# Layer 1 FFN weight quantisation: abs-sums and rounding moved to the Vector engine, in four parts per weight

A Trainium2 kernel in raw Bass, reviewed for correctness before it was run.

## The reference

~~~python
import numpy as np
import jax
import jax.numpy as jnp
def _softmax(x, axis=-1):
    return jax.nn.softmax(x, axis=axis)
def _gelu(x):
    return jax.nn.gelu(x, approximate=True)
def _silu(x):
    return jax.nn.silu(x)
def _sigmoid(x):
    return jax.nn.sigmoid(x)
def _layernorm(x, axis=-1, eps=1e-05):
    m = jnp.mean(x, axis=axis, keepdims=True)
    v = jnp.var(x, axis=axis, keepdims=True)
    return (x - m) / jnp.sqrt(v + eps)
def _scatter_add(tgt, idx, src, axis=0):
    return tgt.at[idx].add(src)
def _segment_sum(src, seg, n):
    return jax.ops.segment_sum(src, seg, n)
kernel_name = 'mk_xattn_ffn_d2_seqx_r4_5a370c'
def setup_inputs(seed: int=0):
    np.random.seed(seed)
    _w = jnp.asarray
    def _rec_inputs():
        import jax
        import jax.numpy as jnp
        _rk = jax.random.key(seed)
        x = -0.0003929 + 0.9999 * jax.random.normal(jax.random.fold_in(_rk, 1), (32, 128, 256), jnp.float32)
        _lenS = 128 - jax.random.randint(jax.random.fold_in(_rk, 7), (32,), 0, max(1, 128 // 4) + 1, jnp.int32)
        _lenS2 = 128 - jax.random.randint(jax.random.fold_in(_rk, 8), (32,), 0, max(1, 128 // 4) + 1, jnp.int32)
        _ctx_1024P = jax.random.normal(jax.random.fold_in(_rk, 11), (32, 16, 256), jnp.float32)
        _ctx_1024c = jax.random.dirichlet(jax.random.fold_in(_rk, 511), 0.3 * jnp.ones((16,), jnp.float32), (32, 128))
        _ctx_1024t = jnp.einsum('bsk,bkd->bsd', _ctx_1024c, _ctx_1024P)
        _ctx_1024t = _ctx_1024t * jax.lax.rsqrt(jnp.mean(jnp.square(_ctx_1024t)) + 1e-12) * 0.953939
        ctx_1024 = 2.81802e-05 + 1.00001 * (_ctx_1024t + 0.3 * jax.random.normal(jax.random.fold_in(_rk, 611), (32, 128, 256), jnp.float32))
        _validS = jnp.arange(128)[None, :] < _lenS[:, None]
        _validS2 = jnp.arange(128)[None, :] < _lenS2[:, None]
        _causal = jnp.tril(jnp.ones((128, 128), dtype=bool))
        mask_BxS_bk1 = jnp.broadcast_to(_validS[:, :], (32, 128))
        return (x, ctx_1024, mask_BxS_bk1)
    x, ctx_1024, mask_BxS_bk1 = _rec_inputs()
    def _L0_xattn_setup():
        import jax, jax.numpy as jnp
        import numpy as np
        B, L, D = (4, 1024, 256)
        key = jax.random.key(seed)
        k1, k2 = jax.random.split(key)
        Q = jax.random.normal(k1, (B, L, D), dtype=jnp.float32)
        K = jax.random.normal(k2, (B, L, D), dtype=jnp.float32)
        return {'Q': Q, 'K': K}
    _L0_xattn_all = _L0_xattn_setup()
    _L0_xattn_in = {k: v for k, v in _L0_xattn_all.items() if k in ()}
    del _L0_xattn_all
    def _L0_ffn_setup():
        import jax, jax.numpy as jnp
        import numpy as np
        TOP_K = 2
        key = jax.random.key(seed)
        k1, k2, k3, k4 = jax.random.split(key, 4)
        B, T, D, H, E = (2, 512, 256, 512, 8)
        x = jax.random.normal(k1, (B, T, D), dtype=jnp.float32)
        w12 = jax.random.normal(k2, (E, 2 * H, D), dtype=jnp.float32) * D ** (-0.5)
        w3 = jax.random.normal(k3, (E, D, H), dtype=jnp.float32) * H ** (-0.5)
        gate_w = jax.random.normal(k4, (E, D), dtype=jnp.float32) * D ** (-0.5)
        return {'x': x, 'w12': w12, 'w3': w3, 'gate_w': gate_w}
    _L0_ffn_all = _L0_ffn_setup()
    _L0_ffn_in = {k: v for k, v in _L0_ffn_all.items() if k in ('w12', 'w3', 'gate_w')}
    del _L0_ffn_all
    def _L1_xattn_setup():
        import jax, jax.numpy as jnp
        import numpy as np
        B, S, D = (16, 512, 256)
        NEG_BIG = 1000000000.0
        key0 = jax.random.key(seed)
        kq, kk, kv, km = jax.random.split(key0, 4)
        query = jax.random.normal(kq, (B, S, D), dtype=jnp.float32)
        key = jax.random.normal(kk, (B, S, D), dtype=jnp.float32)
        value = jax.random.normal(kv, (B, S, D), dtype=jnp.float32)
        mask = jax.random.randint(km, (B, S), 0, 2).astype(jnp.bool_)
        return {'query': query, 'key': key, 'value': value, 'mask': mask}
    _L1_xattn_all = _L1_xattn_setup()
    _L1_xattn_in = {k: v for k, v in _L1_xattn_all.items() if k in ()}
    del _L1_xattn_all
    def _L1_ffn_setup():
        import jax, jax.numpy as jnp
        import numpy as np
        EPS = 1e-05
        def rmsnorm(x):
            var = jnp.mean(jnp.square(x), axis=-1, keepdims=True)
            return x * jax.lax.rsqrt(var + 1e-06)
        def activation_quant(x):
            scale = 127.0 / jnp.clip(jnp.max(jnp.abs(x), axis=-1, keepdims=True), EPS, None)
            return jnp.clip(jnp.round(x * scale), -128, 127) / scale
        def weight_quant(w):
            scale = 1.0 / jnp.clip(jnp.mean(jnp.abs(w)), EPS, None)
            return jnp.clip(jnp.round(w * scale), -1, 1) / scale
        def bitlinear(x, w, b):
            xn = rmsnorm(x)
            xq = xn + jax.lax.stop_gradient(activation_quant(xn) - xn)
            wq = w + jax.lax.stop_gradient(weight_quant(w) - w)
            return jnp.einsum('bsi,oi->bso', xq, wq) + b
        key = jax.random.key(seed)
        k1, k2, k3 = jax.random.split(key, 3)
        B, S, D, H = (4, 512, 256, 1024)
        x = jax.random.normal(k1, (B, S, D), dtype=jnp.float32)
        w1 = jax.random.normal(k2, (H, D), dtype=jnp.float32) * D ** (-0.5)
        b1 = jnp.zeros((H,), dtype=jnp.float32)
        w2 = jax.random.normal(k3, (D, H), dtype=jnp.float32) * H ** (-0.5)
        b2 = jnp.zeros((D,), dtype=jnp.float32)
        return {'x': x, 'w1': w1, 'b1': b1, 'w2': w2, 'b2': b2}
    _L1_ffn_all = _L1_ffn_setup()
    _L1_ffn_in = {k: v for k, v in _L1_ffn_all.items() if k in ('w1', 'b1', 'w2', 'b2')}
    del _L1_ffn_all
    return {'x': x, 'ctx_1024': ctx_1024, 'mask_BxS_bk1': mask_BxS_bk1, 'L0_ffn_w12': _L0_ffn_in['w12'], 'L0_ffn_w3': _L0_ffn_in['w3'], 'L0_ffn_gate_w': _L0_ffn_in['gate_w'], 'L1_ffn_w1': _L1_ffn_in['w1'], 'L1_ffn_b1': _L1_ffn_in['b1'], 'L1_ffn_w2': _L1_ffn_in['w2'], 'L1_ffn_b2': _L1_ffn_in['b2']}
def reference(x, ctx_1024, mask_BxS_bk1, L0_ffn_w12, L0_ffn_w3, L0_ffn_gate_w, L1_ffn_w1, L1_ffn_b1, L1_ffn_w2, L1_ffn_b2):
    import jax
    import jax.numpy as jnp
    def _L0_xattn_ref(Q, K):
        import jax, jax.numpy as jnp
        import numpy as np
        B, L, D = (4, 1024, 256)
        scores = jnp.einsum('btd,bsd->bts', K, K)
        Lq = Q.shape[1]
        mask = jnp.tril(jnp.ones((Lq, Lq), dtype=scores.dtype))
        scores = scores * mask[None, :, :]
        Q_proj = jnp.einsum('bts,bsd->btd', scores, Q)
        return Q + Q_proj
    def _L0_ffn_ref(x, w12, w3, gate_w):
        import jax, jax.numpy as jnp
        import numpy as np
        TOP_K = 2
        E = gate_w.shape[0]
        H = w3.shape[-1]
        scores = jnp.einsum('btd,ed->bte', x, gate_w)
        topk_scores, topk_idx = jax.lax.top_k(scores, TOP_K)
        topk_probs = jax.nn.softmax(topk_scores, axis=-1)
        total_probs = jnp.sum(jax.nn.one_hot(topk_idx, E, dtype=topk_probs.dtype) * topk_probs[..., None], axis=-2)
        h12 = jnp.einsum('btd,ehd->bteh', x, w12)
        h1, h2 = (h12[..., :H], h12[..., H:])
        hidden = jax.nn.silu(h1) * h2
        expert_out = jnp.einsum('bteh,edh->bted', hidden, w3)
        y = jnp.sum(total_probs[..., None] * expert_out, axis=-2)
        return y
    def _L1_xattn_ref(query, key, value, mask):
        import jax, jax.numpy as jnp
        import numpy as np
        B, S, D = (16, 512, 256)
        NEG_BIG = 1000000000.0
        d = query.shape[-1]
        scale = 1.0 / jnp.sqrt(jnp.asarray(d, dtype=query.dtype))
        e = jnp.einsum('bid,bjd->bij', query, key) * scale
        m = mask.astype(query.dtype)[:, :, None]
        e = e - (1.0 - m) * NEG_BIG
        a = jax.nn.softmax(e, axis=-1)
        return jnp.einsum('bij,bjd->bid', a, value)
    def _L1_ffn_ref(x, w1, b1, w2, b2):
        import jax, jax.numpy as jnp
        import numpy as np
        EPS = 1e-05
        def rmsnorm(x):
            var = jnp.mean(jnp.square(x), axis=-1, keepdims=True)
            return x * jax.lax.rsqrt(var + 1e-06)
        def activation_quant(x):
            scale = 127.0 / jnp.clip(jnp.max(jnp.abs(x), axis=-1, keepdims=True), EPS, None)
            return jnp.clip(jnp.round(x * scale), -128, 127) / scale
        def weight_quant(w):
            scale = 1.0 / jnp.clip(jnp.mean(jnp.abs(w)), EPS, None)
            return jnp.clip(jnp.round(w * scale), -1, 1) / scale
        def bitlinear(x, w, b):
            xn = rmsnorm(x)
            xq = xn + jax.lax.stop_gradient(activation_quant(xn) - xn)
            wq = w + jax.lax.stop_gradient(weight_quant(w) - w)
            return jnp.einsum('bsi,oi->bso', xq, wq) + b
        h = bitlinear(x, w1, b1)
        h = jax.nn.gelu(h, approximate=False)
        return bitlinear(h, w2, b2)
    x = x + _L0_xattn_ref(_layernorm(x, axis=-1), ctx_1024)
    x = x + _L0_ffn_ref(_layernorm(x, axis=-1), L0_ffn_w12, L0_ffn_w3, L0_ffn_gate_w)
    x = x + _L1_xattn_ref(_layernorm(x, axis=-1), ctx_1024, ctx_1024, mask_BxS_bk1)
    x = x + _L1_ffn_ref(_layernorm(x, axis=-1), L1_ffn_w1, L1_ffn_b1, L1_ffn_w2, L1_ffn_b2)
    return x
_drawn_inputs = setup_inputs
def setup_inputs(seed=0):
    import zlib
    import numpy as np
    out = dict(_drawn_inputs(seed))
    spreads = {'L1_ffn_b1': (0.0, 2.0), 'L1_ffn_b2': (0.0, 2.0)}
    factors = {'L0_ffn_w12': 8.0,
     'L0_ffn_w3': 8.0,
     'L0_ffn_gate_w': 8.0,
     'L1_ffn_w1': 64.0,
     'L1_ffn_w2': 64.0}
    for name, (base, spread) in spreads.items():
        noise = np.random.default_rng([zlib.crc32(name.encode()), seed]).standard_normal(out[name].shape)
        drawn = base * np.exp(spread * noise) if base else spread * noise
        out[name] = jnp.asarray(drawn.astype(out[name].dtype))
    for name, factor in factors.items():
        out[name] = (out[name] * factor).astype(out[name].dtype)
    return out
~~~

## The kernel before

This version passed the check below.

Parts that the change does not touch are left out, as marked.

~~~python
from contextlib import ExitStack
from functools import partial
from itertools import islice
import concourse.bass as bass
from concourse import mybir
ALU = mybir.AluOpType
ACT = mybir.ActivationFunctionType
DT = mybir.dt
F32, F32R, F16, BF16 = DT.float32, DT.float32r, DT.float16, DT.bfloat16
I32, U32, U8 = DT.int32, DT.uint32, DT.uint8
AX_X = mybir.AxisListType.X
P = 128
T = 32
D = 256
DC = D // P
E = 8
H = 512
HC = H // P
F = 1024
FC = F // P
Q = 4
NQ = T // Q
R = 2 * Q
NR = T // R
NB = 2 * T + E - 1
REGION = T * P + P
SPARE = E * REGION
Z_ROWS = SPARE + (E - 1) * P
ZP = 14
HANDED = 8
ZW = 2 * D + 8
PAD = NB * P
TOKENS = PAD + 2 * T * P
SOON = 20
NB1 = 32
EARLY = 16
KEPT = 48
ROWS_AT, SUMS_AT, NORMS_AT = (56, 58, 63, 67), 54, 64
WEIGH = 8
ZB = 4
READ = 8
LN_EPS = 1e-5
RMS_EPS = 1e-6
QUANT_EPS = 1e-5
NEG_BIG = 1e9
Z_SCALE = 1024.0
ROUND = 1.5 * 2.0 ** 23
LOW_MID = 0x4600
ROUND_LOW = ROUND + LOW_MID
LOW_STEP = 256.0
LOW_OFFSET = 6.0
RSQRT_SEED = 0x5F3759DF
HUGE = 3e38
# ... lines 54 to 106 left out
VARIANCE_N = 8
RSQRT_N = 11
# ... lines 109 to 113 left out
def build(nc, x, turned, c_rows, c_turned, mask, w12, w3, gate, w1, b1, w2, b2, out):
    z_rows = nc.dram_tensor("z_rows", (Z_ROWS, ZW // 2), I32, kind="Internal").ap()
    token_rows = nc.dram_tensor("rows_of_tokens", (TOKENS, D), F32, kind="Internal").ap()
    b1_rows = nc.dram_tensor("b1_part_rows", (2, F), F32, kind="Internal").ap()
    whole = ExitStack()
    with whole:
        def sbw(name, shape, dt):
            return whole.enter_context(nc.sbuf_tensor(name, shape, dt))
        def sem(name):
            return whole.enter_context(nc.semaphore(name))
        PS = whole.enter_context(nc.psum_tensor("banks", [P, 8, 512], F32))
# ... lines 125 to 131 left out
        def sbm(name, shape, dt):
            return moe.enter_context(nc.sbuf_tensor(name, shape, dt))
# ... lines 134 to 170 left out
def layer0(nc, beside, sem, sbm, PS, X1, ident, ident16, rowmask, zp, W12, W3, blk_slot, blk_row,
# ... lines 172 to 191 left out
    with st:
        def sb(name, shape, dt=F32):
            return st.enter_context(nc.sbuf_tensor(name, shape, dt))
# ... lines 195 to 241 left out
        LG = sb("logits", [P, T, E])
# ... lines 243 to 276 left out
        SCALE = 13
        FIRST_LINKS, SECOND_LINKS = 17, 19
        SET_UP = 9
        NORM, LATE_NORM = 17, VARIANCE_N + RSQRT_N + 3
        PICK, PUT = 13, 7
        MADE = 18
        ORDERED, SPREAD1, TABLE1 = 16, 25, 29
        SPREAD2, TABLE2 = TABLE1 + 28, TABLE1 + 32
        TAILS = 16 * (E + 2)
# ... lines 286 to 303 left out
        ROUTES = ((0, 4), (4, 8), (8, 14), (14, 20), (20, 32))
        route_end = [t1 for t0, t1 in ROUTES]
        LAST = len(ROUTES) - 1
        SOON_ROUTES = route_end.index(SOON) + 1
# ... lines 308 to 313 left out
        SPARE_BANK = 5
        UP_BANKS = (1, 2, 3, 4, 0)
# ... lines 316 to 321 left out
        TOTAL_STEP = 25
        TABLE_STEP = 27
        LOWS = ((0, 0, 768), (0, 768, 1536), (0, 1536, 2048), (1, 0, 256), (1, 256, 1024))
        NLOW = len(LOWS)
        HIGHS = ((0, 0, 1024), (0, 1024, 2048), (1, 0, 1024))
# ... lines 327 to 332 left out
        RANK_AT, EXP_AT, PUT_AT, TABLE_AT, SPREAD_AT = 8, 9, 10, 13, 22
        MOVED = [32 * len(range(k, T, ZP)) for k in range(ZP)]
# ... lines 335 to 355 left out
        def sync(sp):
# ... lines 357 to 364 left out
            def load_w12(e):
                sp.dma_start(raw(0, slice(e, e + 1)), w12[:, e, :]).then_inc(w_in[e], 16)
            def load_w3(e):
                sp.dma_start(raw(1, slice(e, e + 1)), w3[:, e, :, :].rearrange("p c d -> p (c d)")).then_inc(w_in[e], 16)
            def lay_out(g0):
                sp.dma_start(by_token[:, 0, Q * g0:Q * g0 + Q, :], X1[:, Q * g0:Q * g0 + Q, :]).then_inc(rows_in[g0], 16)
# ... lines 371 to 436 left out
        def gpsimd(pool):
            pool.memset(ones[:, :], 1.0).then_inc(ones_made, 1)
            pool.memset(ident[:, :], 0.0).then_inc(ones_made, 1)
            pool.wait_ge(ones_made, 2)
# ... lines 441 to 445 left out
            pool.tensor_copy(ident16[:, :], ident[:, :]).then_inc(made, 1)
            pool.tensor_copy(ones16[:, :], ones[:, :]).then_inc(made, 1)
            pool.affine_select(out=lower16[:, :], in_=ones[:, :], compare_op=ALU.is_gt, fill=0.0,
                               base=0, pattern=[[1, P]], channel_multiplier=-1).then_inc(made, 1)
            def iota(ap, pattern, base):
                pool.iota(ap, pattern, base=base, channel_multiplier=0,
                          allow_small_or_imprecise_dtypes=True).then_inc(made, 1)
            iota(rev_e[:, :], [[-1, E]], E)
            iota(exp_e[:, :], [[1, 2 * E + 1]], 0)
# ... lines 455 to 460 left out
            pool.iota(own_j[:, :], [[0, 1]], base=0, channel_multiplier=1,
                      allow_small_or_imprecise_dtypes=True).then_inc(made, 1)
            pool.memset(nil[:, :], 0.0).then_inc(made, 1)
            pool.memset(told[:, :, 3], 0.0).then_inc(made, 1)
            pool.iota(told[:, :, 0], [[1, T]], base=PAD + T * P, channel_multiplier=T,
                      allow_small_or_imprecise_dtypes=True).then_inc(made, 1)
            pool.iota(spill[:, :], [[P, NB]], base=0, channel_multiplier=1,
                      allow_small_or_imprecise_dtypes=True).then_inc(made, 1)
            def scatter(t):
                pool.wait_ge(put, PUT * (route_of[t] + 1))
# ... lines 471 to 520 left out
        def scalar(act):
            a = nc.scalar
            def square(e, n, count):
                after(act, squared, count - 1)
                act.wait_ge(w_in[e], 32)
                at = slice(e, e + 1)
                a.activation(junk[:, count % 2, :], raw(0, at)[:, n * 2 * H:(n + 1) * 2 * H] if n < 2 else raw(1, at), ACT.Square, accum_out=ss[:, 3 * e + n:3 * e + n + 1]).then_inc(squared, 1)
            def high_w(k, kind):
                after(act, w_low, NLOW * k - (3, 0)[kind] if k else 0)
                a.activation(part(kind, to[k], 0), raw(kind, own_slot[k]), ACT.Copy,
                             scale=by_rank[:, 7 + kind, k:k + 1]).then_inc(w_high, 1)
            def high_part(k, n):
                kind, c0, c1 = HIGHS[n]
                after(act, w_low, NLOW * k - (3, 0)[kind])
                a.activation(part(kind, to[k], 0)[:, c0:c1], raw(kind, own_slot[k])[:, c0:c1], ACT.Copy,
                             scale=by_rank[:, 7 + kind, k:k + 1]).then_inc(w_high, 1)
            def make_y(t):
                after(act, qp_made, t - (Q - 1))
                act.wait_ge(norms_made, NORM * (batch_x[t] + 1))
                c = col_x[t]
                a.activation(y[:, t % Q, 0:D], x_row(t), ACT.Identity, scale=nsc[:, c:c + 1],
                             bias=nbi[:, c:c + 1]).then_inc(y_made, 1)
            def make_z(t):
                after(act, zl_made, t - 1)
                act.wait_ge(norms_made, normed(batch_z[t]))
                c = col_z[t]
                a.activation(z[:, t % 2, :], x_row(t), ACT.Identity, scale=nsc[:, c:c + 1],
                             bias=nbi[:, c:c + 1]).then_inc(z_made, 1)
            def high_z(t):
                after(act, scattered[t % ZP], 32 * (t // ZP))
# ... lines 551 to 565 left out
            def keep_y(j, u):
# ... lines 567 to 572 left out
                act.wait_ge(yo_made, j + 1)
                a.activation(X1[:, kept_at(j), :], PS[:, 6 + u, 0:D], ACT.Copy, scale=weight[:, j:j + 1]).then_inc(ye_made, 1)
            count = 0
            for s0 in range(T):
# ... lines 577 to 620 left out
        def tensor(pe):
            def scores(t):
# ... lines 623 to 625 left out
                for c in range(DC):
                    chunk = cT[:, t % (2 * Q), c * P:(c + 1) * P]
                    pe.matmul(bank, chunk, chunk, start=(c == 0), stop=False)
                pe.matmul(bank, ident16[:, :], ident16[:, :], start=False, stop=True).then_inc(sc_made, 1)
            def gate_x(t):
                n = t // 2
                after(pe, xg_kept, n - 1)
                pe.wait_ge(c_in[n % 4], 16 * (n // 4) + 16)
                for u in range(2):
                    for c in range(DC):
                        mm = pe.matmul(PS[:, 4 + n % 2, u * E:(u + 1) * E],
                                       cT[:, (t + u) % (2 * Q), (DC + c) * P:(DC + c + 1) * P], gT[:, c, :],
                                       start=(c == 0), stop=(c == DC - 1))
                mm.then_inc(xg_made, 1)
            def product(t):
                after(pe, x1_made, t - 1)
# ... lines 642 to 647 left out
            def rank(r):
# ... lines 649 to 655 left out
                for t in range(t0, t1):
                    mm = pe.matmul(bank[:, (t + 1 - t0) * E:], ones16[:, :],
                                   both[:, t:t + 1, :].broadcast_to([P, t1 - t, E]),
                                   start=False, stop=(t == t1 - 1), skip_group_check=True)
                mm.then_inc(ranked, 1)
            def total():
                pe.wait_ge(squared, 3 * E)
                pe.matmul(PS[:, 6, 0:3 * E], ones[:, :], ss[:, :], start=True, stop=True).then_inc(totalled, 1)
            def spread_out(again):
                n = NB - NB1 if again else NB1
                pe.wait_ge(tables, SPREAD2 if again else SPREAD1)
                pe.matmul(PS[:, SPARE_BANK if again else 6, 0:6 * n], ones[0:n, :], spread_of(again)[0:n, :, :].rearrange("p c j -> p (c j)"),
                          start=True, stop=True).then_inc(spread_made, 1)
            def may_go_up(j):
                if j < NB:
# ... lines 671 to 674 left out
            def up(j, u):
                for half, done in ((0, h1_made), (1, h2_made)):
                    for hc in range(HC):
                        at = half * H + hc * P
                        n = 0
                        for c in range(DC):
                            for zpart, wp in ((0, 0), (1, 0), (0, 1)):
# ... lines 682 to 685 left out
                                n += 1
                    mm.then_inc(done, 1)
            def down(j, u, e):
                pe.wait_ge(gl_made, j + 1)
                after(pe, ye_made, j - 1)
                n = 0
                for c in range(HC):
                    for gg, wp in ((gh, 1), (gh, 0), (gl, 0)):
# ... lines 694 to 697 left out
                        if n == 3 * HC - 2:
                            may_go_up(j + 3)
                mm.then_inc(yo_made, 1)
            pe.wait_ge(made, MADE)
            pe.wait_ge(gm_in, 32)
            for c in range(DC):
                mm = pe.matmul(PS[:, 7, 0:E], ones[:, :], gT[:, c, :], start=(c == 0), stop=(c == DC - 1))
            mm.then_inc(g_summed, 1)
            pe.wait_ge(set_up, SET_UP)
            for s0 in range(T + 1):
# ... lines 708 to 748 left out
        def vector(dve):
# ... lines 750 to 784 left out
            def norms(b):
# ... lines 786 to 838 left out
                assert ch.n == NORM
            def scale():
                ch = Chain(dve, scaled, 0)
                dve.wait_ge(totalled, 1)
# ... lines 843 to 1058 left out
            def late_tables():
                n = NB - NB1
                K = 2 * E
# ... lines 1062 to 1267 left out
            for j in range(NB):
# ... lines 1269 to 1284 left out
                if j + 3 < NB:
                    hold(j + 3, 1 - u)
                    if j < SPREAD_AT:
                        more(j)
                if j + 1 < NB:
                    hidden(j + 1, 1 - u)
                    if j < SPREAD_AT:
                        more(j)
                for piece in low_at.get(j, ()):
                    low_w(*piece)
                if j + 1 < NB:
                    rest_g(j + 1, 1 - u)
                    if j < SPREAD_AT:
                        more(j)
                if (j + 2) % READ == 0 and j + 2 < NB:
                    weigh((j + 2) // READ)
                if SUMS_AT <= j < SUMS_AT + EARLY:
                    beside["sum"](dve, j - SUMS_AT)
    return sync, gpsimd, scalar, tensor, vector, all_handed, rows_in, w_in, [32] * R, work, win_made, ye_made
RB = 2 * R
def layer1(nc, beside, sem, PS, X1, ident, ident16, rowmask, zp, token_rows, cd, ctd, b1, b1_rows, b2, w1, w2, od, steps_done, x_in, c_in, c_before, late_tile, held, handed_on):
    st = ExitStack()
    with st:
        def sb(name, shape, dt=F32):
            return st.enter_context(nc.sbuf_tensor(name, shape, dt))
        w1q = sb("w1_ternary", [P, DC, F], F16)
        w2q = sb("w2_ternary", [P, FC, D], F16)
        wmean = sb("w_means", [P, 2])
        wmore = sb("w_means_by_step", [P, 2])
        magic = sb("magic", [P, 3])
        b3 = sb("b1_parts", [P, F], F32R)
        b2b = sb("b2_rows", [P, D])
        st3 = sb("x3_moments", [P, T, 6])
        low_sel = sb("mid_shares", [P, 2], F16)
        one16 = sb("ones16_ffn", [P, P], F16)
        w2mid = sb("w2_mid_parts", [P, D], F16)
        b1c = sb("b1_in", [P, F // P])
        bhl = sb("b1_high_low", [P, 2, F // P], F32R)
        cs = zp[:, :, :].rearrange("p z d -> p (z d)")[:, 0:R * D].bitcast(F32).rearrange("p (t d) -> p t d", t=R)
        small_home = zp[:, :, :].rearrange("p z d -> p (z d)")[:, R * D + Q * D:].bitcast(F32)
        early_rows = [late_tile[:, 0:Q * D].rearrange("p (t d) -> p t d", t=Q),
                      zp[:, :, :].rearrange("p z d -> p (z d)")[:, R * D:R * D + Q * D].bitcast(F32)
                      .rearrange("p (t d) -> p t d", t=Q)]
        cTs = sb("c1_T_in", [P, R, DC * P])
        ones = sb("ones_ffn", [P, P])
        wst = sb("w_ffn_in", [P, 2, DC * F])
        sums = sb("abs_sums", [P, 2])
        rec = sb("w_scales", [P, 2])
        rows = sb("expert_rows_in", [P, RB, D])
        qT = sb("q_T", [P, 2, D])
        qs = sb("q_neg", [P, R, D])
        ne = sb("neg_scores", [P, Q, P])
        least = sb("neg_max", [P, Q])
        pr = sb("exps", [P, Q, P])
        pT = sb("exps_T", [P, 2, P])
        total = sb("exp_sums", [P, Q])
        inv = sb("exp_invs", [P, Q])
        stt = small_home[:, 0:6 * T].rearrange("p (t s) -> p t s", s=6)
        var, rst, gap = (small_home[:, n:n + R] for n in range(6 * T, 6 * T + 3 * R, R))
        small = small_home[:, 7 * T:7 * T + 2 * R].rearrange("p (k n) -> p k n", k=2)
        qsc, qbi = small_home[:, 8 * T:9 * T], small_home[:, 9 * T:10 * T]
        b_in, b1_moved = sem("b_in"), sem("b1_moved")
        b3_made = sem("b1_parts")
        r_in = [sem(f"rows_in{k}") for k in range(RB // Q)]
        w_in = [sem("w1_in"), sem("w2_in")]
        w_summed, w_total, scales_made, magic_made, w_round, w_sign = (sem("w_" + n) for n in (
            "summed", "totalled", "scales", "magic", "rounded", "ternary"))
        x2_own, x2_stat, norms_made, q_made = (sem("a1_" + n) for n in ("x2", "x2_stat", "norms", "q"))
        qt_made, qt_kept, sc_made, ne_made, p_made = (sem("a1_" + n) for n in (
# ... lines 1354 to 1356 left out
        LINKS = VARIANCE_N + RSQRT_N + 3
        NORM_N = VARIANCE_N + RSQRT_N
        def normed(b):
            return LINKS * (b + 1)
        NORMS = ((0, R), (R, EARLY), (EARLY, EARLY + Q), (EARLY + Q, EARLY + R), (EARLY + R, T))
        norm_of = [[t0 <= t < t1 for t0, t1 in NORMS].index(True) for t in range(T)]
        taken_at = {t - EARLY + Q: [t] for t in range(EARLY, T)}
        summed = list(range(EARLY)) + [t for s in range(T) for t in taken_at.get(s, ())]
        sums_done = {t: i + 1 for i, t in enumerate(summed)}
        d = sb("x_centred", [P, R, D])
# ... lines 1367 to 1390 left out
        RS = 12
        HB = tuple((t, t + Q) for t in range(0, T - Q, Q)) + ((T - Q, T - Q // 2), (T - Q // 2, T))
        h_batch = [[t0 <= t < t1 for t0, t1 in HB].index(True) for t in range(T)]
        h_ended = {t1: n for n, (t0, t1) in enumerate(HB)}
        NORMED = tuple((t, t + R) for t in range(0, T, R))
        L1, L2 = 7, 4
        LATE = 9
        XT, BT, YS, SC = 7, 6, (5, 0), (2, 6)
# ... lines 1399 to 1449 left out
        def make_q(act, i, k):
# ... lines 1451 to 1453 left out
            nc.scalar.activation(qs[:, k, :], x_row(i, k), ACT.Identity, scale=qsc[:, t:t + 1],
                                 bias=qbi[:, t:t + 1]).then_inc(q_made, 1)
        def first_q(act):
            act.wait_ge(held, NB)
            make_q(act, 0, 0)
        beside.update({"rows": early_quad, "sum": early_sum, "norms": first_norms, "q": first_q})
        if True:
            def sync(sp):
# ... lines 1462 to 1473 left out
                def load_w(n, part):
                    cols = slice(part * 512, (part + 1) * 512)
                    sp.dma_start(wst[:, n, cols], (w1, w2)[n].rearrange("p c w -> p (c w)")[:, cols]).then_inc(w_in[n], 16)
                for t in range(0, R, 2):
                    load_c(t)
# ... lines 1479 to 1491 left out
                for t in range(R, T, 2):
# ... lines 1493 to 1496 left out
                    if t == 2 * R:
                        sp.wait_ge(b1_moved, 32)
                        sp.wait_ge(magic_made, 9)
                        sp.dma_start(b3[0:2, :].bitcast(F32), b1_rows[:, :]).then_inc(b1_moved, 16)
                        sp.dma_start(b3[2:3, :].bitcast(F32), b1_rows[0:1, :]).then_inc(b1_moved, 16)
# ... lines 1502 to 1507 left out
            def gpsimd(pool):
                norms(pool, 1)
                pool.memset(ones[:, :], 1.0).then_inc(magic_made, 1)
                pool.memset(magic[:, 0:1], ROUND).then_inc(magic_made, 1)
                pool.memset(magic[:, 1:2], -ROUND).then_inc(magic_made, 1)
                pool.memset(one16[:, :], 1.0).then_inc(magic_made, 1)
                for n, value in enumerate((-4.0, -2.0)):
                    pool.memset(low_sel[:, n:n + 1], value).then_inc(magic_made, 1)
                pool.memset(magic[:, 2:3], -LOW_OFFSET).then_inc(magic_made, 1)
                pool.memset(b3[:, :].bitcast(F32), 0.0).then_inc(magic_made, 1)
                pool.memset(ialT[:, :, :].bitcast(F32), 0.0).then_inc(magic_made, 1)
                def centre(t):
                    after(pool, t1_made, t - (R - 1))
                    pool.wait_ge(fnorms, 4 + NORM_N * [t0 <= t < t1 for t0, t1 in NORMED].index(True))
                    pool.tensor_tensor(d[:, t % R, :], X1[:, t, :], fmean[:, t:t + 1].broadcast_to([P, D]), ALU.subtract)\
                        .then_inc(d_made, 1)
# ... lines 1524 to 1555 left out
                def rsqrt_h(b):
                    t0, t1 = HB[b]
                    cols = slice(t0 % R, t0 % R + t1 - t0)
                    ch = Chain(pool, r2_made, RS * b)
                    y, w, u, g = (a[:, t0 % Q:t0 % Q + t1 - t0] for a in (r2, v2, tm2, g2))
# ... lines 1561 to 1578 left out
                        advance(links, RS)
                        links = rsqrt_h(h_ended[s])
                    advance(links, 3 if s < T - Q else RS)
            def scalar(act):
                a = nc.scalar
                def keep_turned(i, k):
                    after(act, sc_made, R * i + (k - 1))
                    act.wait_ge(qt_made, R * i + (k + 1))
                    a.activation(qT[:, k % 2, :], PS[:, k % 2, 0:D], ACT.Copy).then_inc(qt_kept, 1)
                def exps(i, k):
                    after(act, pt_made, R * i + (k - 3))
                    after(act, inv_made, R * i + (k - 3))
                    act.wait_ge(ne_made, R * i + (k + 1))
                    a.activation(pr[:, k % Q, :], ne[:, k % Q, :], ACT.Exp, scale=-1.0,
                                 bias=least[:, k % Q:k % Q + 1], accum_out=total[:, k % Q:k % Q + 1]).then_inc(p_made, 1)
                def keep_pt(i, k):
                    after(act, o_made, R * i + (k - 1))
                    act.wait_ge(pt_made, R * i + (k + 1))
                    a.activation(pT[:, k % 2, :], PS[:, 3, 0:P], ACT.Copy).then_inc(pt_kept, 1)
                def wq(n):
                    return (w1q, w2q)[n][:, :, :].rearrange("p c d -> p (c d)")
                def size_w(n):
                    act.wait_ge(w_in[n], 64)
                    a.activation(wq(n), wst[:, n, :], ACT.Abs, accum_out=sums[:, n:n + 1]).then_inc(w_summed, 1)
                def round_w(n):
                    act.wait_ge(magic_made, 7)
                    act.wait_ge(scales_made, 2 * n + 2)
                    a.activation(wst[:, n, :], wst[:, n, :], ACT.Identity, scale=rec[:, n:n + 1],
                                 bias=magic[:, 0:1]).then_inc(w_round, 1)
                def sign_w(n):
                    act.wait_ge(w_round, n + 1)
                    a.activation(wq(n), wst[:, n, :], ACT.Sign, bias=magic[:, 1:2]).then_inc(w_sign, 1)
                def group(i):
                    for k in range(R):
                        at_tile(keep_turned, i, k, 0)
                        at_tile(partial(make_q, act), i, k, -1)
                        at_tile(exps, i, k, 2)
                        at_tile(keep_pt, i, k, 3)
                        if i == 2 and k < 2:
                            size_w(k)
                        if (i == 2 and k >= 6) or (i == 3 and k < 2):
                            (round_w, sign_w)[k % 2]((k + 2) // 2 % 2)
                for i in range(NR + 1):
                    group(i)
                def keep_b(b):
                    act.wait_ge(magic_made, 9)
                    after(act, h_made, Q * (b - 1))
                    act.wait_ge(bt_made, b + 1)
                    a.activation(ialT[0:3, b % 2, :], PS[0:3, BT, :], ACT.Copy).then_inc(bt_kept, 1)
                def gelu(t):
                    after(act, t2_made, t - (R - 1))
                    act.wait_ge(h_made, t + 1)
                    a.activation(h[:, t % R, :], PS[:, 1:3, :].rearrange("p a b -> p (a b)"), ACT.Gelu,
                                 scale=al[:, t % R:t % R + 1]).then_inc(gelu_made, 1)
                def square(t):
                    if t % Q == 0:
                        after(act, r2_made, RS * (t // Q - 2) + 1)
                    after(act, sq_made, t)
                    act.wait_ge(gelu_made, t + 1)
                    a.activation(junk[:, :], h[:, t % R, :], ACT.Square, accum_out=ss[:, t % R:t % R + 1]).then_inc(sq_made, 1)
                def keep_ht(t):
                    after(act, y_made, t - 1)
                    act.wait_ge(ht_made, t + 1)
                    a.activation(hT[:, t % 2, :], PS[:, 3 + t % 2, :].bitcast(F16), ACT.Copy).then_inc(ht_kept, 1)
                keep_b(0)
                for s in range(T + LATE):
                    if 1 <= s <= T:
                        square(s - 1)
                    if s < T:
                        gelu(s)
                    if s % Q == 2 and s + 2 < T:
                        keep_b(s // Q + 1)
                    if 0 <= s - 6 < T:
                        keep_ht(s - 6)
            def tensor(pe):
                def turn(i, k):
                    after(pe, qt_kept, R * i + (k - 1))
                    pe.wait_ge(q_made, R * i + (k + 1))
                    for c in range(DC):
                        mm = pe.transpose(PS[:, k % 2, c * P:(c + 1) * P], qs[:, k, c * P:(c + 1) * P], ident[:, :])
                    mm.then_inc(qt_made, 1)
                def scores(i, k):
                    after(pe, ne_made, R * i + (k - 1))
                    pe.wait_ge(qt_kept, R * i + (k + 1))
                    if i == 0 and k == 1:
                        pe.wait_ge(handed_on, NB)
                    pe.wait_ge(c_in[k // 2], 32 * i + (32 + c_before[k // 2]))
                    for c in range(DC):
                        mm = pe.matmul(PS[:, SC[k % 2], 0:P], qT[:, k % 2, c * P:(c + 1) * P],
                                       cTs[:, k, c * P:(c + 1) * P], start=(c == 0), stop=(c == DC - 1))
                    mm.then_inc(sc_made, 1)
                def turn_p(i, k):
                    after(pe, pt_kept, R * i + k)
                    for _ in range(3):
                        pe.matmul(PS[:, 3, P:4 * P], ident16[:, :], ident16[:, :].unsqueeze(1).broadcast_to([P, 3, P]),
                                  start=True, stop=True)
                    pe.wait_ge(p_made, R * i + (k + 1))
                    pe.transpose(PS[:, 3, 0:P], pr[:, k % Q, :], ident[:, :]).then_inc(pt_made, 1)
                def product(i, k):
                    after(pe, x3_made, R * i + (k - 1))
                    pe.wait_ge(pt_kept, R * i + (k + 1))
                    pe.matmul(PS[:, 4 + k % 2, 0:D], pT[:, k % 2, :],
                              cs[:, k, :], start=True, stop=True)\
                        .then_inc(o_made, 1)
                def group(i):
                    for k in range(R):
                        at_tile(turn, i, k, 0)
                        at_tile(scores, i, k, 1)
                        at_tile(turn_p, i, k, 3)
                        at_tile(product, i, k, 4)
                        if i == 2 and k in (2, 3):
                            total(k - 2)
                def total(n):
                    pe.wait_ge(magic_made, 7)
                    pe.wait_ge(w_summed, n + 1)
                    pe.matmul(PS[:, 7, n:n + 1], ones[:, :], sums[:, n:n + 1], start=True, stop=True).then_inc(w_total, 1)
                def mid_sums():
                    pe.wait_ge(w_sign, 2)
                    pe.wait_ge(scales_made, 4)
                    for c in range(FC):
                        mm = pe.matmul(PS[0:2, 7, 0:D], low_sel[:, :], w2q[:, c, :], start=(c == 0), stop=(c == FC - 1))
                    mm.then_inc(w_mid, 1)
                for i in range(NR):
                    group(i)
                mid_sums()
                group(NR)
                def turn_x(t):
                    after(pe, xt_kept, t)
                    pe.wait_ge(t1_made, t + 1)
                    for c in range(DC):
                        mm = pe.transpose(PS[:, XT, 0:P].bitcast(F16)[:, c * P:(c + 1) * P],
                                          low_half(t1[:, t % Q, c * P:(c + 1) * P]), ident16[:, :])
                    mm.then_inc(xt_made, 1)
                def turn_b(b):
                    pe.wait_ge(links1, L1 * (b + 1))
                    after(pe, bt_kept, b)
                    for n in range(Q):
                        mm = pe.transpose(PS[0:3, BT, n * P:(n + 1) * P], ial3[:, n, :].bitcast(F32), ident[:, :])
                    mm.then_inc(bt_made, 1)
                def up(t):
                    if t % Q == 0:
# ... lines 1720 to 1726 left out
                    for half in range(2):
                        mm = pe.matmul(PS[:, 1 + half, :], ialT[:, t // Q % 2, (t % Q) * P:(t % Q + 1) * P],
                                       b3[:, half * 512:(half + 1) * 512], start=False, stop=True)
                    mm.then_inc(h_made, 1)
                def turn_h(t):
                    if t == 0:
# ... lines 1733 to 1736 left out
                    for c in range(FC):
                        mm = pe.transpose(PS[:, 3 + t % 2, :].bitcast(F16)[:, c * P:(c + 1) * P],
                                          low_half(t2[:, t % Q, c * P:(c + 1) * P]), ident16[:, :])
                    mm.then_inc(ht_made, 1)
                def down(t):
                    after(pe, fin_made, t - 1)
                    pe.wait_ge(ht_kept, t + 1)
                    bank = PS[:, YS[t % 2], 0:D]
                    pe.matmul(bank, one16[0:2, :], w2mid[0:2, :], start=True, stop=False)
                    for c in range(FC):
                        mm = pe.matmul(bank, hT[:, t % 2, c * P:(c + 1) * P], w2q[:, c, :], start=False, stop=(c == FC - 1))
                    mm.then_inc(y_made, 1)
                pe.wait_ge(w2_mid, 1)
                pe.wait_ge(ne_made, T)
# ... lines 1751 to 1754 left out
                for s in range(T + LATE):
                    if s + 1 < T:
                        turn_x(s + 1)
                    if s < T:
                        up(s)
                    if s % Q == 1 and s + 3 < T:
                        turn_b(s // Q + 1)
                    if 0 <= s - 7 < T:
# ... lines 1763 to 1765 left out
            def vector(dve):
                v = nc.vector
                def masked(i, k):
                    after(dve, p_made, R * i + (k - 3))
                    dve.wait_ge(sc_made, R * i + (k + 1))
                    v.tensor_scalar(ne[:, k % Q, :], PS[:, SC[k % 2], 0:P], rowmask[:, at(i, k)], HUGE, ALU.add, ALU.min,
                                    accum_out=least[:, k % Q:k % Q + 1]).then_inc(ne_made, 1)
                def invert(i, k):
                    after(dve, x3_made, R * i + (k - 3))
                    dve.wait_ge(p_made, R * i + (k + 1))
                    v.reciprocal(inv[:, k % Q:k % Q + 1], total[:, k % Q:k % Q + 1]).then_inc(inv_made, 1)
                def add_out(i, k):
                    dve.wait_ge(o_made, R * i + (k + 1))
                    dve.wait_ge(inv_made, R * i + (k + 1))
                    v.scalar_tensor_tensor(out=x_row(i, k), in0=PS[:, 4 + k % 2, 0:D], scalar=inv[:, k % Q:k % Q + 1],
                                           in1=x_row(i, k), op0=ALU.mult, op1=ALU.add).then_inc(x3_made, 1)
                def moments_x3(i, k):
                    apart(dve, x3_made, R * i + (k + 1))
                    v.bn_stats(st3[:, at(i, k), :].rearrange("p a s -> p (a s)"), x_row(i, k)).then_inc(x3_stat, 1)
                def group(i):
                    for k in range(R):
                        s = R * i + k
                        at_tile(masked, i, k, 1)
                        for t in taken_at.get(s, ()):
                            sum_own(dve, t)
                        at_tile(add_out, i, k, 5)
                        at_tile(invert, i, k, 3)
                        at_tile(moments_x3, i, k, 6)
                        for t in taken_at.get(s, ()):
                            moments_x(dve, t)
                        if s == 3:
                            b1_parts()
                        if s == 21:
                            for n in range(2):
                                mean_of(n)
                        if s == 22:
                            dve.wait_ge(scales_made, 4)
                            v.tensor_scalar(wmore[:, :], wmean[:, :], LOW_STEP / 127.0, None, ALU.mult).then_inc(scales_made, 1)
                        if T - Q <= s < T + Q:
                            largest_x(s - (T - Q))
                        if T <= s < T + Q:
                            advance(first_x, 2)
                def b1_parts():
                    dve.wait_ge(b1_moved, 16)
                    v.tensor_copy(bhl[:, 0, :], b1c[:, :]).then_inc(b3_made, 1)
                    dve.wait_ge(b3_made, 1)
                    v.tensor_tensor(bhl[:, 1, :], b1c[:, :], bhl[:, 0, :].bitcast(F32), ALU.subtract).then_inc(b3_made, 1)
                def mean_of(n):
                    dve.wait_ge(w_total, n + 1)
                    v.tensor_scalar(wmean[:, n:n + 1], PS[:, 7, n:n + 1], 1.0 / (D * F), QUANT_EPS, ALU.mult, ALU.max)\
                        .then_inc(scales_made, 1)
                    dve.wait_ge(scales_made, 2 * n + 1)
                    v.reciprocal(rec[:, n:n + 1], wmean[:, n:n + 1]).then_inc(scales_made, 1)
                def largest_x(t):
                    dve.wait_ge(d_made, t + 1)
                    v.tensor_reduce(am[:, t % R:t % R + 1], d[:, t % R, :], AX_X, ALU.max, apply_absolute_value=True)\
                        .then_inc(am_made, 1)
                def scale_x(b):
                    c0 = b % 2 * Q
                    cols = slice(c0, c0 + Q)
                    if b == 0:
                        dve.wait_ge(scales_made, 5)
                    dve.wait_ge(am_made, Q * b + Q)
                    dve.wait_ge(fnorms, NORM_N * (Q * b // R + 1))
# ... lines 1830 to 1854 left out
                def largest_h(t):
                    dve.wait_ge(gelu_made, t + 1)
                    v.tensor_reduce(am2[:, t % R:t % R + 1], h[:, t % R, :], AX_X, ALU.max, apply_absolute_value=True)\
                        .then_inc(am2_made, 1)
                def scale_h(b):
                    t0, t1 = HB[b]
                    cols = slice(t0 % R, t0 % R + t1 - t0)
                    own = slice(t0 % Q, t0 % Q + t1 - t0)
                    ch = Chain(dve, links2, L2 * b)
                    dve.wait_ge(am2_made, t1)
# ... lines 1865 to 1933 left out
def kernel(x, ctx_1024, mask_BxS_bk1, L0_ffn_w12, L0_ffn_w3, L0_ffn_gate_w, L1_ffn_w1, L1_ffn_b1, L1_ffn_w2, L1_ffn_b2):
# ... lines 1935 to 1955 left out
    for name, a in laid.items():
        a = np.ascontiguousarray(a)
        arrays[f"in_{name}"] = a
        args.append(nc.dram_tensor(f"in_{name}", a.shape, mybir.dt.from_np(a.dtype), kind="ExternalInput").ap())
    out = nc.dram_tensor("out", (P, T, D), F32, kind="ExternalOutput").ap()
# ... lines 1961 to 1964 left out
~~~

## The change

The change takes the ternary-weight preparation of the second FFN off the Scalar engine, which is busy with exponentials. The absolute sums become `tensor_reduce` and the rounding becomes `tensor_scalar` on the Vector engine. Only the sign stays on the Scalar engine. Each weight is cut into four 512-column parts, and the parts are spread over attention steps 16 to 27 with the two weights overlapping. The Tensor engine adds the four partial sums of a weight in one PSUM accumulation group.

~~~diff
--- before.py
+++ after.py
@@ -1302,8 +1302,15 @@
                     beside["sum"](dve, j - SUMS_AT)
     return sync, gpsimd, scalar, tensor, vector, all_handed, rows_in, w_in, [32] * R, work, win_made, ye_made
 RB = 2 * R
 def layer1(nc, beside, sem, PS, X1, ident, ident16, rowmask, zp, token_rows, cd, ctd, b1, b1_rows, b2, w1, w2, od, steps_done, x_in, c_in, c_before, late_tile, held, handed_on):
+    W_PARTS, MAGIC = 4, 7
+    size_at = {16 + q: [(0, q)] for q in range(W_PARTS)}
+    size_at.update({18 + q: size_at.get(18 + q, []) + [(1, q)] for q in range(W_PARTS)})
+    round_at = {21 + q: [(0, q)] for q in range(W_PARTS)}
+    round_at.update({23 + q: round_at.get(23 + q, []) + [(1, q)] for q in range(W_PARTS)})
+    sign_at = {22 + q: [(0, q)] for q in range(W_PARTS)}
+    sign_at.update({24 + q: sign_at.get(24 + q, []) + [(1, q)] for q in range(W_PARTS)})
     st = ExitStack()
     with st:
         def sb(name, shape, dt=F32):
             return st.enter_context(nc.sbuf_tensor(name, shape, dt))
@@ -1327,9 +1334,9 @@
                       .rearrange("p (t d) -> p t d", t=Q)]
         cTs = sb("c1_T_in", [P, R, DC * P])
         ones = sb("ones_ffn", [P, P])
         wst = sb("w_ffn_in", [P, 2, DC * F])
-        sums = sb("abs_sums", [P, 2])
+        sums = sb("abs_sums", [P, 2, W_PARTS])
         rec = sb("w_scales", [P, 2])
         rows = sb("expert_rows_in", [P, RB, D])
         qT = sb("q_T", [P, 2, D])
         qs = sb("q_neg", [P, R, D])
@@ -1596,29 +1603,21 @@
                     act.wait_ge(pt_made, R * i + (k + 1))
                     a.activation(pT[:, k % 2, :], PS[:, 3, 0:P], ACT.Copy).then_inc(pt_kept, 1)
                 def wq(n):
                     return (w1q, w2q)[n][:, :, :].rearrange("p c d -> p (c d)")
-                def size_w(n):
-                    act.wait_ge(w_in[n], 64)
-                    a.activation(wq(n), wst[:, n, :], ACT.Abs, accum_out=sums[:, n:n + 1]).then_inc(w_summed, 1)
-                def round_w(n):
-                    act.wait_ge(magic_made, 7)
-                    act.wait_ge(scales_made, 2 * n + 2)
-                    a.activation(wst[:, n, :], wst[:, n, :], ACT.Identity, scale=rec[:, n:n + 1],
-                                 bias=magic[:, 0:1]).then_inc(w_round, 1)
-                def sign_w(n):
-                    act.wait_ge(w_round, n + 1)
-                    a.activation(wq(n), wst[:, n, :], ACT.Sign, bias=magic[:, 1:2]).then_inc(w_sign, 1)
+                def sign_w(n, q):
+                    act.wait_ge(magic_made, MAGIC)
+                    act.wait_ge(w_round, W_PARTS * n + q + 1)
+                    cols = slice(q * 512, (q + 1) * 512)
+                    a.activation(wq(n)[:, cols], wst[:, n, cols], ACT.Sign, bias=magic[:, 1:2]).then_inc(w_sign, 1)
                 def group(i):
                     for k in range(R):
                         at_tile(keep_turned, i, k, 0)
                         at_tile(partial(make_q, act), i, k, -1)
                         at_tile(exps, i, k, 2)
                         at_tile(keep_pt, i, k, 3)
-                        if i == 2 and k < 2:
-                            size_w(k)
-                        if (i == 2 and k >= 6) or (i == 3 and k < 2):
-                            (round_w, sign_w)[k % 2]((k + 2) // 2 % 2)
+                        for n, q in sign_at.get(R * i + k, ()):
+                            sign_w(n, q)
                 for i in range(NR + 1):
                     group(i)
                 def keep_b(b):
                     act.wait_ge(magic_made, 9)
@@ -1685,16 +1684,19 @@
                         at_tile(turn, i, k, 0)
                         at_tile(scores, i, k, 1)
                         at_tile(turn_p, i, k, 3)
                         at_tile(product, i, k, 4)
-                        if i == 2 and k in (2, 3):
-                            total(k - 2)
+                        if i == 2 and k in (3, 5):
+                            total(k // 2 - 1)
                 def total(n):
                     pe.wait_ge(magic_made, 7)
-                    pe.wait_ge(w_summed, n + 1)
-                    pe.matmul(PS[:, 7, n:n + 1], ones[:, :], sums[:, n:n + 1], start=True, stop=True).then_inc(w_total, 1)
+                    pe.wait_ge(w_summed, W_PARTS * (n + 1))
+                    for q in range(W_PARTS):
+                        mm = pe.matmul(PS[:, 7, n:n + 1], ones[:, :], sums[:, n, q:q + 1], start=(q == 0),
+                                       stop=(q == W_PARTS - 1))
+                    mm.then_inc(w_total, 1)
                 def mid_sums():
-                    pe.wait_ge(w_sign, 2)
+                    pe.wait_ge(w_sign, 2 * W_PARTS)
                     pe.wait_ge(scales_made, 4)
                     for c in range(FC):
                         mm = pe.matmul(PS[0:2, 7, 0:D], low_sel[:, :], w2q[:, c, :], start=(c == 0), stop=(c == FC - 1))
                     mm.then_inc(w_mid, 1)
@@ -1794,18 +1796,31 @@
                         for t in taken_at.get(s, ()):
                             moments_x(dve, t)
                         if s == 3:
                             b1_parts()
-                        if s == 21:
-                            for n in range(2):
-                                mean_of(n)
-                        if s == 22:
+                        for n, q in size_at.get(s, ()):
+                            size_w(n, q)
+                        if s in (20, 22):
+                            mean_of(s // 2 - 10)
+                        for n, q in round_at.get(s, ()):
+                            round_w(n, q)
+                        if s == 23:
                             dve.wait_ge(scales_made, 4)
                             v.tensor_scalar(wmore[:, :], wmean[:, :], LOW_STEP / 127.0, None, ALU.mult).then_inc(scales_made, 1)
                         if T - Q <= s < T + Q:
                             largest_x(s - (T - Q))
                         if T <= s < T + Q:
                             advance(first_x, 2)
+                def size_w(n, q):
+                    if q == 0:
+                        dve.wait_ge(w_in[n], 64)
+                    v.tensor_reduce(sums[:, n, q:q + 1], wst[:, n, q * 512:(q + 1) * 512], AX_X, ALU.add,
+                                    apply_absolute_value=True).then_inc(w_summed, 1)
+                def round_w(n, q):
+                    dve.wait_ge(scales_made, 2 * n + 2)
+                    cols = slice(q * 512, (q + 1) * 512)
+                    v.tensor_scalar(wst[:, n, cols], wst[:, n, cols], rec[:, n:n + 1], ROUND, ALU.mult, ALU.add)\
+                        .then_inc(w_round, 1)
                 def b1_parts():
                     dve.wait_ge(b1_moved, 16)
                     v.tensor_copy(bhl[:, 0, :], b1c[:, :]).then_inc(b3_made, 1)
                     dve.wait_ge(b3_made, 1)
~~~

## The check

The check is the build for the chip, then a run in the instruction-level simulator with its race detector on. The run must end, and the outputs must be finite and agree with the reference within bounds. The ways it can end:

A. it passes
B. a data race: two accesses to the same memory (SBUF, PSUM or DRAM) that nothing orders, a PSUM bank conflict among them
C. a semaphore race: a wait that different increments can meet, or an increment or clear that is not ordered with a wait and can change what the wait sees
D. deadlock or hang: instructions wait on each other for ever, whether the build finds the cycle, the simulator stops, or the run times out
E. NaN or inf turns up in an output or on the way
F. wrong values: finite, but they differ from the reference by more than the check allows
G. a read of memory that was never written or still holds another tile's data, or an access out of bounds
H. the build refuses the kernel: no space, an operand or instruction that the hardware rules do not allow, or a check of the builder such as low-precision accumulation
I. the chip stops the program with an error

## The review, before the run

**Step tables.** With `W_PARTS = 4`, the tables evaluate to these orders.
- `size_at`: 16 (0,0); 17 (0,1); 18 (0,2),(1,0); 19 (0,3),(1,1); 20 (1,2); 21 (1,3).
- `round_at`: 21 (0,0); 22 (0,1); 23 (0,2),(1,0); 24 (0,3),(1,1); 25 (1,2); 26 (1,3).
- `sign_at`: the `round_at` order, one step later.

The two weights interleave, so a semaphore value does not map to `W_PARTS * n + q + 1`.

**`sums` / `w_summed` (least trusted).** The Vector engine increments `w_summed` in the order (0,0)=1, (0,1)=2, (0,2)=3, (1,0)=4, (0,3)=5, (1,1)=6, (1,2)=7, (1,3)=8. `total(0)` waits `pe.wait_ge(w_summed, W_PARTS * (n + 1))`, which is 4. That value is reached by part (1,0). The matmul loop then reads `sums[:, 0, 3:4]`, which only increment 5 covers.

Another ordering could still save it. `total(0)` runs at PE step 19, after `scores` of tile 18, `turn_p` of tile 16 and `product` of tile 15.
- `scores` waits for `ne_made` about 17, which is Vector step 17.
- `product` waits for `x3_made` about 14, which is Vector step 18.
- The `p_made`, `pt_kept` and `qt_kept` waits lead back to Vector step 17 or earlier.
- `magic_made` comes from Pool.

None of these reaches `size_w(0, 3)` at Vector step 19. That instruction also sits behind `masked`, `sum_own`, `add_out`, `invert` and the moments of its step. The PE read therefore probably runs before the write. The Trainium skill's architecture overview says engines run in parallel unless a semaphore orders them. This is an unordered write and read of SBUF. On values, `wmean[:, 0:1]` would be built from stale or NaN bytes.

**`total(1)`.** It waits for 8, the last increment, so all its parts are covered.

**`w_round` / `sign_w`.** The same interleave appears: `sign_w(0, 3)` waits for 4, but its part is increment 5. On the Scalar engine, `sign_w(1, 0)` comes earlier, at step 24, and waits for 5. The queue has already passed 5 when (0,3) is issued at step 25. (0,0) to (0,2) wait for 1 to 3, and (1,0) to (1,3) wait for 5 to 8. All of these are safe.

**Bank 7.** `mean_of(0)` reads `PS[:, 7, 0:1]` at Vector step 20. `total(1)` writes the bank only after `w_summed` 8, from step 21. The wait on `scales_made` inside `mean_of` ensures that its read is complete. `start=True` for n=1 clears bits while group 0 is closed, which the skill's PSUM page allows. `mid_sums` waits for `w_sign` 8 and `scales_made` 4. Safe.

**`scales_made`.** `mean_of(0)` gives 1 and 2, `mean_of(1)` gives 3 and 4, and `wmore` at step 23 gives 5. `round_w` waits for 2 or 4, and `scale_x` waits for 5. The counts agree.

**`wst`.** `w_in[n]` reaches 64 from four loads of 16, and the Vector engine waits for it at q=0. Weight 0 is rounded only after its total; part (0,3) is rounded at step 24, after the step-23 wait for 4, hence after `w_summed` 8. In-place rounding uses identical input and output addresses. Safe.

**Deadlock.** Scalar step 24 waits for Vector step 24, which needs Scalar only through step 23. PE step 21 waits for Vector step 21, whose `masked` needs `scores` issued earlier in that PE step. The visible waits show no cycle.

**Numerics and operands.** A mult followed by adding `ROUND` in fp32 matches the reference's product-then-round. `magic[:, 1:2]` is covered by `MAGIC = 7`. The reduce output is `[P, 1]`, and `sums` grows by only 24 bytes per partition.

Chances: A 3%, B 82%, C 2%, D 2%, E 4%, F 3%, G 3%, H 1%, I 0%.

Forecast: B.

## The result

The version read memory that it had not written, or went out of bounds.

~~~text
RuntimeError: Attempt to read data for sbuf tensor abs_sums (id: 98) accessed memory that's potentially conflicting with
  - w12_slots (line 133, 
~~~

## The repair

A later version passed the same check. Against the failing version:

~~~diff
--- before.py
+++ after.py
@@ -1298,24 +1298,22 @@
                         more(j)
                 if (j + 2) % READ == 0 and j + 2 < NB:
                     weigh((j + 2) // READ)
                 if SUMS_AT <= j < SUMS_AT + EARLY:
                     beside["sum"](dve, j - SUMS_AT)
     return sync, gpsimd, scalar, tensor, vector, all_handed, rows_in, w_in, [32] * R, work, win_made, ye_made
 RB = 2 * R
 def layer1(nc, beside, sem, PS, X1, ident, ident16, rowmask, zp, token_rows, cd, ctd, b1, b1_rows, b2, w1, w2, od, steps_done, x_in, c_in, c_before, late_tile, held, handed_on):
     W_PARTS, MAGIC = 4, 7
-    size_at = {16 + q: [(0, q)] for q in range(W_PARTS)}
-    size_at.update({18 + q: size_at.get(18 + q, []) + [(1, q)] for q in range(W_PARTS)})
-    round_at = {21 + q: [(0, q)] for q in range(W_PARTS)}
-    round_at.update({23 + q: round_at.get(23 + q, []) + [(1, q)] for q in range(W_PARTS)})
-    sign_at = {22 + q: [(0, q)] for q in range(W_PARTS)}
-    sign_at.update({24 + q: sign_at.get(24 + q, []) + [(1, q)] for q in range(W_PARTS)})
+    quarters = [(n, q) for n in range(2) for q in range(W_PARTS)]
+    size_at = {16 + m: quarters[2 * m:2 * m + 2] for m in range(W_PARTS)}
+    round_at = {21 + m: quarters[2 * m:2 * m + 2] for m in range(W_PARTS)}
+    sign_at = {22 + m: [nq] for m, nq in enumerate(quarters)}
     st = ExitStack()
     with st:
         def sb(name, shape, dt=F32):
             return st.enter_context(nc.sbuf_tensor(name, shape, dt))
         w1q = sb("w1_ternary", [P, DC, F], F16)
         w2q = sb("w2_ternary", [P, FC, D], F16)
         wmean = sb("w_means", [P, 2])
         wmore = sb("w_means_by_step", [P, 2])
         magic = sb("magic", [P, 3])
@@ -1684,18 +1682,19 @@
                         at_tile(turn, i, k, 0)
                         at_tile(scores, i, k, 1)
                         at_tile(turn_p, i, k, 3)
                         at_tile(product, i, k, 4)
                         if i == 2 and k in (3, 5):
                             total(k // 2 - 1)
                 def total(n):
                     pe.wait_ge(magic_made, 7)
                     pe.wait_ge(w_summed, W_PARTS * (n + 1))
+                    after(pe, scales_made, n)
                     for q in range(W_PARTS):
                         mm = pe.matmul(PS[:, 7, n:n + 1], ones[:, :], sums[:, n, q:q + 1], start=(q == 0),
                                        stop=(q == W_PARTS - 1))
                     mm.then_inc(w_total, 1)
                 def mid_sums():
                     pe.wait_ge(w_sign, 2 * W_PARTS)
                     pe.wait_ge(scales_made, 4)
                     for c in range(FC):
                         mm = pe.matmul(PS[0:2, 7, 0:D], low_sel[:, :], w2q[:, c, :], start=(c == 0), stop=(c == FC - 1))
@@ -1794,19 +1793,19 @@
                         at_tile(invert, i, k, 3)
                         at_tile(moments_x3, i, k, 6)
                         for t in taken_at.get(s, ()):
                             moments_x(dve, t)
                         if s == 3:
                             b1_parts()
                         for n, q in size_at.get(s, ()):
                             size_w(n, q)
                         if s in (20, 22):
-                            mean_of(s // 2 - 10)
+                            mean_of((s - 20) // 2)
                         for n, q in round_at.get(s, ()):
                             round_w(n, q)
                         if s == 23:
                             dve.wait_ge(scales_made, 4)
                             v.tensor_scalar(wmore[:, :], wmean[:, :], LOW_STEP / 127.0, None, ALU.mult).then_inc(scales_made, 1)
                         if T - Q <= s < T + Q:
                             largest_x(s - (T - Q))
                         if T <= s < T + Q:
                             advance(first_x, 2)
~~~

## Which parts matter

Each of these was run through the same check:

- only the part of the repair at lines 1307 to 1312 (from `size_at = {16 + q: [(0, q)] for q in range(W_PARTS)}`) of the failing version: failed with a data race ("PsumBankConflict: PSUM bank conflict (core 0): PE WRITE(banks) and the earlier DVE READ(banks) both use PSUM bank 7, partitions 0-31, and nothing orders them: the earlier instruction is DVE instruction #977 and engine PE is only synchronized with DVE instructions through #974. Two engines may not access one 2048-byte PSUM bank within the same 32-partition quadrant at the same time, reads included and whether or not their bytes overlap (here partitions 0-127 on DVE and 0-127 on PE): the bank is one single-ported RAM per partition and the hardware does not")
- only the part of the repair at lines 1693 to 1693 (from `for q in range(W_PARTS):`) of the failing version: read memory that it had not written, or went out of bounds, as before
- only the part of the repair at lines 1803 to 1803 (from `mean_of(s // 2 - 10)`) of the failing version: read memory that it had not written, or went out of bounds, as before
- the repair without its part at lines 1307 to 1312 (from `size_at = {16 + q: [(0, q)] for q in range(W_PARTS)}`) of the failing version: read memory that it had not written, or went out of bounds, as before
- the repair without its part at lines 1693 to 1693 (from `for q in range(W_PARTS):`) of the failing version: failed with a data race ("PsumBankConflict: PSUM bank conflict (core 0): PE WRITE(banks) and the earlier DVE READ(banks) both use PSUM bank 7, partitions 0-31, and nothing orders them: the earlier instruction is DVE instruction #977 and engine PE is only synchronized with DVE instructions through #974. Two engines may not access one 2048-byte PSUM bank within the same 32-partition quadrant at the same time, reads included and whether or not their bytes overlap (here partitions 0-127 on DVE and 0-127 on PE): the bank is one single-ported RAM per partition and the hardware does not")
- the repair without its part at lines 1803 to 1803 (from `mean_of(s // 2 - 10)`) of the failing version: passed the check

## Why

The fault lies in the step tables together with one wait in `total`. `size_at` interleaves the two weights, but `pe.wait_ge(w_summed, W_PARTS * (n + 1))` assumes that all four parts of weight 0 come before any part of weight 1.

The tables evaluate to these Vector engine steps:
- 16: (0,0)
- 17: (0,1)
- 18: (0,2), then (1,0)
- 19: (0,3), then (1,1)
- 20: (1,2)
- 21: (1,3)

Each `size_w` adds 1 to `w_summed`. The value 4 is therefore reached by (1,0) in step 18, and (0,3) is the fifth increment.

`total(0)` stands at `i == 2`, `k == 3`, which is Tensor engine step 19. It waits for 4 and then reads `sums[:, 0, q:q + 1]` for q = 0 to 3. Nothing visible makes it wait for the write of `sums[:, 0, 3:4]`.

In the run the read came first. At that moment the column had no write under `abs_sums`, and its bytes still counted as those of `w12_slots`. The message places `w12_slots` at line 133, the `return moe.enter_context(...)` line of `sbm`, so it belongs to another stack of tensors. That is the reported conflict. The message is cut off and names neither the column nor the instruction; column 3 of weight 0 follows from the count.

The new tables remove this fault. `size_at` becomes (0,0),(0,1) at 16; (0,2),(0,3) at 17; (1,0),(1,1) at 18; (1,2),(1,3) at 19. Increment 4 is now (0,3), so the unchanged wait covers all four columns of `sums` that `total(0)` reads. This is a cure, because the count now stands for the right write. With the other two parts but without the tables, the check fails as before.

The new order needs a second line. In the failing version, (1,3) came at step 21, after `mean_of(0)` had read bank 7 in step 20. A wait for 8 therefore also ordered `total(1)` behind that read. In the new order all eight sums are done by step 19, before the read. `total(1)` could then write bank 7 while `mean_of(0)` was still to read it.

The run with the tables alone fits this: a `PsumBankConflict` on bank 7, a PE write against an earlier DVE read that nothing orders; the message names neither `total(1)` nor `mean_of(0)`. The run without the `total` part shows the same message. `after(pe, scales_made, n)` restores the order, since `mean_of(0)` raises `scales_made` with the very instruction that reads the bank. The definition of `after` is left out, so its exact wait is inferred. This line does nothing for the original fault: alone, it fails as before.

Changing `mean_of(s // 2 - 10)` to `mean_of((s - 20) // 2)` changes nothing. Both give 0 at s = 20 and 1 at s = 22, and the repair without it passed.

The three tables were only run together. By the code, `size_at` alone decides the `w_summed` order. Whether `round_at` and `sign_at` had to change is not settled. The old `sign_w(0, 3)` waited for 4 although its part was increment 5, but `sign_w(1, 0)` before it on the same queue had already waited for 5.

A smaller repair would keep the interleave and let `total(0)` wait for 5 (not run).

## On a chip

Yes, probably: if the Tensor engine reads before `size_w(0, 3)` writes, leftover SBUF bytes enter the mean of weight 0 (`w1`), and with it that weight's ternary values, without any message the code would raise. This rests on the code and on the Trainium skill's "Trainium Architecture — The Big Picture", which says engines run in parallel, are ordered only by semaphores, and that unsynchronised access to shared memory is a real hazard. No chip run is shown.

## The review in hindsight

The review named the cause exactly: `w_summed` value 4 is reached by (1,0), while `sums[:, 0, 3:4]` is only covered by increment 5. It gave B 82% and G 3%, so the letter was wrong.

The step that went wrong is "This is an unordered write and read of SBUF", taken as the verdict. Two sentences earlier it had concluded that "The PE read therefore probably runs before the write". It did not ask what the first checker to look at that read would find.

The code gives a strong hint. `size_w(0, 3)` is the only visible writer of that column, so a read before it finds nothing written under `abs_sums`. Layer 0 is also handed `sbm`, which allocates from the `moe` stack, while layer 1 allocates from its own `st`, so such bytes may still belong to an earlier tensor. The objection can then come at the read itself, before the write that would complete a race.

Its bank 7 line was right for this version: `total(1)` followed `mean_of(0)` only because (1,3) came at step 21. The run with the tables alone shows how much that safety depended on the interleave.

## What to carry to other kernels

When work is split into parts that share one counting semaphore, and one compute engine makes all the increments, list them in program order and check that every write the reader needs is among the increments up to its threshold. If the first write of a fresh buffer can come after its read, the simulator's unwritten-read check may speak before its race detector, as it did here.

When a reorder repairs a count, look again at what the old order protected by accident: here the same wait had also kept a PSUM bank write behind another engine's read.
